# Two-layer pre-norm graph network on a 4096-node adjacency matrix

A Trainium2 kernel in raw Bass, and a series of changes to it. Each change is traced through the code, then its result is given.

The adjacency matrix is processed as 64 units, eight row groups by eight column groups, loaded by SP into `raw` and transposed by DVE into `kept`. For layer 0, DVE and ACT turn each tile into distance weights in `wt`, and PE multiplies them with `msg` into `acc0`. Each finished row group passes through `side` and `hid_t` for its residual, normalisation, degree sums and layer-1 `support`. Layer 1 uses a tile at once when its support is ready; otherwise the tile, unless it is (7, 7), is spilled to DRAM and reloaded by Pool for `mix_late`. Each engine runs a fixed program, and counted semaphores order the engines.

## The reference

~~~python
import numpy as np
import jax
import jax.numpy as jnp
def _softmax(x, axis=-1):
    return jax.nn.softmax(x, axis=axis)
def _gelu(x):
    return jax.nn.gelu(x, approximate=True)
def _silu(x):
    return jax.nn.silu(x)
def _sigmoid(x):
    return jax.nn.sigmoid(x)
def _layernorm(x, axis=-1, eps=1e-05):
    m = jnp.mean(x, axis=axis, keepdims=True)
    v = jnp.var(x, axis=axis, keepdims=True)
    return (x - m) / jnp.sqrt(v + eps)
def _scatter_add(tgt, idx, src, axis=0):
    return tgt.at[idx].add(src)
def _segment_sum(src, seg, n):
    return jax.ops.segment_sum(src, seg, n)
kernel_name = 'mk_adj_preln_d2_adj_r2_e70964'
def setup_inputs(seed: int=0):
    np.random.seed(seed)
    _w = jnp.asarray
    def _rec_inputs():
        import jax
        import jax.numpy as jnp
        _gk = jax.random.key(seed)
        x = -0.0005207 + 1.001 * jax.random.normal(jax.random.fold_in(_gk, 1), (4096, 128), jnp.float32)
        _a = jax.random.bernoulli(jax.random.fold_in(_gk, 2), 0.00195312, (4096, 4096))
        _a = jnp.logical_or(_a, jnp.swapaxes(_a, -1, -2))
        _a = jnp.logical_or(_a, jnp.eye(4096, dtype=bool))
        _af = _a.astype(jnp.float32)
        _af = _af * jax.random.uniform(jax.random.fold_in(_gk, 3), (4096, 4096), jnp.float32, 0.05, 2.05)
        adj = _af
        return (x, adj)
    x, adj = _rec_inputs()
    def _L0_gnn_setup():
        import jax, jax.numpy as jnp
        import numpy as np
        N = 4096
        D = 128
        CUTOFF = 1.0
        MU = 1.0
        SIGMA = 0.5
        def sensitivity(r, mu, sigma):
            return jnp.exp(-(1.0 / r - 1.0 / mu) ** 2 / (2.0 * sigma * sigma))
        key = jax.random.key(seed)
        k_z, k_d, k_w = jax.random.split(key, 3)
        z = jax.random.normal(k_z, (N, D), dtype=jnp.float32)
        dist_matrix = jax.random.uniform(k_d, (N, N), dtype=jnp.float32) * 2.0 + 0.05
        W = jax.random.normal(k_w, (D, D), dtype=jnp.float32)
        B = jnp.zeros((D,), dtype=jnp.float32)
        return {'z': z, 'dist_matrix': dist_matrix, 'W': W, 'B': B}
    _L0_gnn_all = _L0_gnn_setup()
    _L0_gnn_in = {k: v for k, v in _L0_gnn_all.items() if k in ('W', 'B')}
    del _L0_gnn_all
    def _L1_gnn_setup():
        import jax, jax.numpy as jnp
        import numpy as np
        N = 4096
        D_IN = 128
        D_OUT = 128
        key = jax.random.key(seed)
        k1, k2, k3 = jax.random.split(key, 3)
        x = jax.random.normal(k1, (N, D_IN), dtype=jnp.float32)
        adj = jax.random.uniform(k2, (N, N), dtype=jnp.float32)
        W = jax.random.normal(k3, (D_OUT, D_IN), dtype=jnp.float32) * (1.0 / np.sqrt(D_IN))
        return {'x': x, 'adj': adj, 'W': W}
    _L1_gnn_all = _L1_gnn_setup()
    _L1_gnn_in = {k: v for k, v in _L1_gnn_all.items() if k in ('W',)}
    del _L1_gnn_all
    return {'x': x, 'adj': adj, 'L0_gnn_W': _L0_gnn_in['W'], 'L0_gnn_B': _L0_gnn_in['B'], 'L1_gnn_W': _L1_gnn_in['W']}
def reference(x, adj, L0_gnn_W, L0_gnn_B, L1_gnn_W):
    import jax
    import jax.numpy as jnp
    def _L0_gnn_ref(z, dist_matrix, W, B):
        import jax, jax.numpy as jnp
        import numpy as np
        N = 4096
        D = 128
        CUTOFF = 1.0
        MU = 1.0
        SIGMA = 0.5
        def sensitivity(r, mu, sigma):
            return jnp.exp(-(1.0 / r - 1.0 / mu) ** 2 / (2.0 * sigma * sigma))
        msg = z @ W + B
        sens = sensitivity(dist_matrix, MU, SIGMA)
        weights = jnp.where(dist_matrix < CUTOFF, sens, 0.0)
        return weights @ msg
    def _L1_gnn_ref(x, adj, W):
        import jax, jax.numpy as jnp
        import numpy as np
        N = 4096
        D_IN = 128
        D_OUT = 128
        A_hat = adj + jnp.eye(adj.shape[0], dtype=adj.dtype)
        d_inv_sqrt = jnp.sum(A_hat, axis=1) ** (-0.5)
        A_norm = d_inv_sqrt[:, None] * A_hat * d_inv_sqrt[None, :]
        support = x @ W.T
        out = A_norm @ support
        return jax.nn.relu(out)
    h = jnp.maximum(_layernorm(x, axis=-1), 0.0)
    x = x + _L0_gnn_ref(h, adj, L0_gnn_W, L0_gnn_B)
    h = jnp.maximum(_layernorm(x, axis=-1), 0.0)
    x = x + _L1_gnn_ref(h, adj, L1_gnn_W)
    return x
_drawn_inputs = setup_inputs
def setup_inputs(seed=0):
    import zlib
    import numpy as np
    out = dict(_drawn_inputs(seed))
    spreads = {'L0_gnn_B': (0.0, 0.435)}
    factors = {}
    for name, (base, spread) in spreads.items():
        noise = np.random.default_rng([zlib.crc32(name.encode()), seed]).standard_normal(out[name].shape)
        drawn = base * np.exp(spread * noise) if base else spread * noise
        out[name] = jnp.asarray(drawn.astype(out[name].dtype))
    for name, factor in factors.items():
        out[name] = (out[name] * factor).astype(out[name].dtype)
    return out
~~~

## The kernel

This version passes the check below.

~~~python
from contextlib import ExitStack
import concourse.bass as bass
from concourse import mybir
P = 128
F32 = mybir.dt.float32
ALU = mybir.AluOpType
ACT = mybir.ActivationFunctionType
AX_X = mybir.AxisListType.X
EPS = 1e-5
CUTOFF = 1.0
LN_GUARD = 2.0 ** -30
G = 8
C4 = 4
Q = 4
B = 32
T = 4
RAW, KEPT, WTS, LATE = 3, 4, 5, 3
LAG = 3
PAIRS = G * C4
UNITS = 2 * PAIRS
ORDER = [[0, 1, 2, 3, 4, 5, 6, 7]]
for turn_row in range(1, G):
    young = turn_row - 1
    ORDER.append([c for c in range(G) if c // 2 != young // 2] + [young ^ 1, young])
def col(u):
    return ORDER[u // G][u % G]
def at_once(u):
    return col(u) < u // G
def spills(u):
    return col(u) >= u // G and (u // G, col(u)) != (G - 1, G - 1)
def spill_count(u):
    return sum(spills(v) for v in range(u % KEPT, u + 1, KEPT))
def once_count(u):
    return sum(at_once(v) for v in range(u + 1))
JOBS = {17: [(0, 0)], 25: [(0, 1)], 28: [(1, 1)],
        33: [(0, 2)], 35: [(1, 2)], 38: [(2, 2)],
        41: [(0, 3)], 43: [(1, 3)], 45: [(2, 3)], 47: [(3, 3)],
        48: [(0, 4)], 49: [(1, 4)], 51: [(2, 4)], 53: [(3, 4)], 55: [(4, 4)],
        56: [(1, 5)], 57: [(2, 5)], 59: [(3, 5)], 61: [(4, 5)], 63: [(5, 5)]}
TAIL = [(2, 6), (3, 6), (4, 6), (5, 6), (6, 6), (0, 5), (0, 6), (1, 6),
        (2, 7), (3, 7), (4, 7), (5, 7), (6, 7), (7, 7), (0, 7), (1, 7)]
IN_TURN = [job for u in sorted(JOBS) for job in JOBS[u]]
LOADED = IN_TURN + [job for job in TAIL if job != (G - 1, G - 1)]
ENDS = [r for r, c in TAIL if c == G - 1]
PE_SUMS = 3
def squared_by_dve(u):
    return u < PE_SUMS * G and u % 2 == 1
def dve_squares(u):
    return sum(squared_by_dve(v) for v in range(u + 1))
def act_squares(u):
    return sum(not squared_by_dve(v) for v in range(u + 1))
def first_job(u):
    return sum(len(JOBS[v]) for v in JOBS if v < u)
def late_slot(j):
    if j < len(IN_TURN):
        return j % LATE
    tail = [(len(IN_TURN) + i) % LATE for i in range(LATE)] + [LATE + i for i in range(2 * RAW)]
    return tail[(j - len(IN_TURN)) % len(tail)]
def slot_before(j):
    return max((i for i in range(j) if late_slot(i) == late_slot(j)), default=None)
def slot_count(j):
    return sum(late_slot(i) == late_slot(j) for i in range(j + 1))
def build(nc, x, adj, w0, b0, w1, out):
    N, D = x.shape
    NT = N // P
    ROWS = N // G
    W = N // (C4 * Q)
    ctx = ExitStack()
    with ctx:
        def sb(name, shape):
            return ctx.enter_context(nc.sbuf_tensor(name, shape, F32))
        def ps(name, shape):
            return ctx.enter_context(nc.psum_tensor(name, shape, F32))
        def sem(name):
            return ctx.enter_context(nc.semaphore(name))
        spill = nc.dram_tensor("adj_t_spill", [G, G, P, T * ROWS], F32, kind="Internal").ap()
        ident = sb("ident", [P, P])
        thirty_second = sb("thirty_second", [P, 1])
        quad_sum = sb("quad_sum", [P, Q, B])
        own_quad = sb("own_quad", [P, T, Q, C4])
        ones = sb("ones", [P, B])
        w0_sb = sb("w0_sb", [D, D])
        w1t = sb("w1t", [D, D])
        b_all = sb("b_all", [P, D])
        x1 = sb("x1", [P, NT, D])
        msg = sb("msg", [P, NT, D])
        support = sb("support", [P, NT, D])
        mixed = sb("mixed", [D, 2, ROWS])
        raw = sb("raw", [P, RAW, 16, W])
        kept = sb("kept", [P, KEPT, T, ROWS])
        late = sb("late", [P, LATE, T, ROWS])
        wt = sb("wt", [P, WTS, T, ROWS])
        x1t = sb("x1t", [D, ROWS])
        hid = sb("hid", [P, T, D])
        hid_t = sb("hid_t", [D, ROWS])
        bn = sb("bn", [P, 8, 6])
        mv = sb("mv", [P, NT, 2])
        var0 = sb("var0", [P, NT])
        rs0 = sb("rs0", [P, NT])
        tmp0 = sb("tmp0", [P, 8])
        bn1 = sb("bn1", [P, T, 6])
        mv1 = sb("mv1", [P, T, 2])
        rowpart = sb("rowpart", [P, 2, T, Q, C4])
        rowown = sb("rowown", [P, T, Q, C4])
        pows = sb("pows", [P, 2, T])
        inv = sb("inv", [P, 2, T])
        tmp1 = sb("tmp1", [P, 2, T])
        scale = sb("scale", [P, T])
        dinv = sb("dinv", [P, NT])
        ones_row = late[0:1, 0, 0, 0:P]
        b_row = late[0:1, 0, 0, P:P + D]
        w1_sb = late[:, 0, 1, 0:D]
        END_SLOT = (UNITS - 4) % KEPT
        mix_end = [kept[:, END_SLOT, i, :] for i in range(2)]
        fin = [kept[:, END_SLOT, 2 + i, :].rearrange("p (a d) -> p a d", a=T) for i in range(2)]
        acc0 = ps("acc0", [D, ROWS])
        side = ps("side", [P, ROWS])
        mix = [ps(f"mix{i}", [D, ROWS]) for i in range(6)]
        once_bank = mix + mix[0:2]
        tail_bank = [acc0, side] + mix[2:] + mix[0:2]
        turn_bank = [mix[2], mix[3]]
        msg_bank = [mix[4], mix[5]]
        sum_bank = [mix[0], mix[3], mix[4]]
        x_loaded = [sem(f"x_loaded{i}") for i in range(C4)]
        w_loaded = sem("w_loaded")
        raw_loaded = [sem(f"raw_loaded{i}") for i in range(RAW)]
        spilled = [sem(f"spilled{i}") for i in range(KEPT)]
        late_loaded = [sem(f"late_loaded{i}") for i in range(LATE + 2 * RAW)]
        out_written = [sem(f"out_written{i}") for i in range(2)]
        ident_zeroed = sem("ident_zeroed")
        ident_done = sem("ident_done")
        ones_done = sem("ones_done")
        quads_done = sem("quads_done")
        small_mm = sem("small_mm")
        small_copied = sem("small_copied")
        bn_done = sem("bn_done")
        mv_done = sem("mv_done")
        var_done = sem("var_done")
        rs_ln = sem("rs_ln")
        rs_exp = sem("rs_exp")
        rs_newton = sem("rs_newton")
        h0_done = sem("h0_done")
        h0_turned = sem("h0_turned")
        h0_t_done = sem("h0_t_done")
        m_multiplied = sem("m_multiplied")
        msg_done = sem("msg_done")
        turned = sem("turned")
        summed = sem("summed")
        cut_done = sem("cut_done")
        ln_done = sem("ln_done")
        inv_done = sem("inv_done")
        square_done = sem("square_done")
        quad_done = sem("quad_done")
        tiles_summed = sem("tiles_summed")
        sums_copied = sem("sums_copied")
        wt_done = sem("wt_done")
        acc0_done = sem("acc0_done")
        once_done = sem("once_done")
        late_done = sem("late_done")
        evicted = sem("evicted")
        quads_summed = sem("quads_summed")
        rows_owned = sem("rows_owned")
        rows_summed = sem("rows_summed")
        x1t_copied = sem("x1t_copied")
        x1_turned = sem("x1_turned")
        x1_done = sem("x1_done")
        stats_done = sem("stats_done")
        moments_done = sem("moments_done")
        hid_done = sem("hid_done")
        pows_done = sem("pows_done")
        pows_ln = sem("pows_ln")
        pows_exp = sem("pows_exp")
        newton = sem("newton")
        scale_done = sem("scale_done")
        hid_turned = sem("hid_turned")
        hid_t_done = sem("hid_t_done")
        sup_multiplied = sem("sup_multiplied")
        sup_done = sem("sup_done")
        mix_copied = sem("mix_copied")
        mix_added = sem("mix_added")
        mix_turned = sem("mix_turned")
        out_summed = sem("out_summed")
        out_relu = sem("out_relu")
        out_done = sem("out_done")
        adj_parts = adj.rearrange("(R e h i) (C q w) -> R h C q i e w", e=16, h=2, i=B, C=C4, q=Q)
        x_parts = x.rearrange("(C q k h i) d -> C h q i k d", C=C4, q=Q, k=T, h=2, i=B)
        out_parts = out.rearrange("(C q k h i) d -> C h q i k d", C=C4, q=Q, k=T, h=2, i=B)
        def late_tile(slot):
            if slot < LATE:
                return late[:, slot]
            half = (slot - LATE) % 2
            return raw[:, (slot - LATE) // 2, half * 8:half * 8 + 8].rearrange("p e w -> p (e w)").rearrange(
                "p (k i) -> p k i", k=T)
        def by_tile(t):
            return t.rearrange("d (q k i) -> d k q i", q=Q, k=T)
        def in_tiles(t):
            return t.rearrange("d (k q i) -> d k q i", k=T, q=Q)
        block = ctx.enter_context(nc.Block())
        @block.sync
        def _(sp):
            def load(n):
                g = n // C4
                if n >= RAW:
                    if n - RAW >= PE_SUMS * C4:
                        sp.wait_ge(summed, n - RAW + 1 - PE_SUMS * C4)
                    sp.wait_ge(turned, 2 * (n - RAW + 1))
                for e in range(0, 16, 4):
                    for q in (0, 2, 1, 3):
                        sp.dma_start(raw[q * B:(q + 1) * B, n % RAW, e:e + 4],
                                     adj_parts[g // 2, g % 2, col(2 * n) // 2, q, :, e:e + 4]
                                     ).then_inc(raw_loaded[n % RAW], 16)
            def load_x(c):
                for h in range(2):
                    for q in range(Q):
                        sp.dma_start(x1[q * B:(q + 1) * B, c * 8 + h * T:c * 8 + h * T + T],
                                     x_parts[c, h, q]).then_inc(x_loaded[c], 16)
            def store(u):
                sp.dma_start(spill[u // G, col(u)],
                             kept[:, u % KEPT].rearrange("p k i -> p (k i)")).then_inc(spilled[u % KEPT], 16)
            sp.dma_start(w0_sb[:], w0).then_inc(w_loaded, 16)
            sp.dma_start(w1_sb, w1).then_inc(w_loaded, 16)
            sp.dma_start(b_row, b0.rearrange("(a d) -> a d", a=1)).then_inc(w_loaded, 16)
            load_x(0)
            load(0)
            load_x(1)
            load(1)
            load_x(2)
            load_x(3)
            load(2)
            for u in range(UNITS):
                if spills(u):
                    sp.wait_ge(turned, u + 1)
                    store(u)
                if u % 2 == 1 and u // 2 + RAW < PAIRS:
                    load(u // 2 + RAW)
            for i, r in enumerate(ENDS):
                sp.wait_ge(out_done, i + 1)
                for q in range(Q):
                    sp.dma_start(out_parts[r // 2, r % 2, q],
                                 fin[i % 2][q * B:(q + 1) * B]).then_inc(out_written[i % 2], 16)
            for i in range(2):
                sp.wait_ge(out_written[i], 64 * (G // 2))
        @block.gpsimd
        def _(pool):
            nc.gpsimd.memset(ident[:], 0.0).then_inc(ident_zeroed, 1)
            nc.gpsimd.memset(ones_row, 1.0)
            nc.gpsimd.memset(ones[:], 1.0)
            nc.gpsimd.memset(thirty_second[:], 1.0 / B).then_inc(ones_done, 1)
            pool.wait_ge(ident_zeroed, 1)
            nc.gpsimd.affine_select(out=ident[:], in_=ident[:], compare_op=ALU.not_equal, fill=1.0, base=0,
                                    pattern=[[-1, P]], channel_multiplier=1).then_inc(ident_done, 1)
            for c in range(1, C4):
                pool.wait_ge(mv_done, c + 1)
                for a in range(c * 8, c * 8 + 8):
                    last = nc.gpsimd.tensor_scalar(support[:, a, :], x1[:, a, :], mv[:, a, 0:1], 0.0,
                                                   ALU.subtract, ALU.max)
                last.then_inc(h0_done, 1)
            for j, (r, c) in enumerate(LOADED):
                slot = late_slot(j)
                u = r * G + ORDER[r].index(c)
                before = slot_before(j)
                if before is not None:
                    pool.wait_ge(late_done, before + 1)
                elif slot >= LATE:
                    last_pair = max(n for n in range(PAIRS) if n % RAW == (slot - LATE) // 2)
                    pool.wait_ge(summed, last_pair + 1 - PE_SUMS * C4)
                    pool.wait_ge(turned, 2 * last_pair + 2)
                pool.wait_ge(spilled[u % KEPT], 16 * spill_count(u))
                pool.dma_start(late_tile(slot).rearrange("p k i -> p (k i)"),
                               spill[r, c]).then_inc(late_loaded[slot], 16)
        @block.tensor
        def _(pe):
            def turn_h0(c):
                pe.wait_ge(h0_done, c + 1)
                if c >= 1:
                    pe.wait_ge(h0_t_done, c)
                for a in range(8):
                    last = nc.tensor.transpose(turn_bank[a // 4][:, (a % 4) * P:(a % 4 + 1) * P],
                                               support[:, c * 8 + a, :], ident[:])
                last.then_inc(h0_turned, 1)
            def multiply_msg(c):
                pe.wait_ge(h0_t_done, c + 1)
                if c >= 1:
                    pe.wait_ge(msg_done, c)
                for a in range(8):
                    src = (hid_t, x1t)[a // 4]
                    last = nc.tensor.matmul(msg_bank[a // 4][:, (a % 4) * P:(a % 4 + 1) * P],
                                            src[:, (a % 4) * P:(a % 4 + 1) * P], w0_sb[:], start=True, stop=True)
                last.then_inc(m_multiplied, 1)
            def multiply_weights(u):
                first, last = u % G == 0, u % G == G - 1
                pe.wait_ge(wt_done, u + 1)
                if u < G and u % 2 == 0:
                    pe.wait_ge(msg_done, u // 2 + 1)
                if first and u >= G:
                    pe.wait_ge(x1t_copied, u // G)
                for k in range(T):
                    mm = nc.tensor.matmul(acc0[:], msg[:, col(u) * T + k, :], wt[:, u % WTS, k, :],
                                          start=(first and k == 0), stop=(last and k == T - 1))
                mm.then_inc(acc0_done, 1)
            def mix_once(u):
                g, c = u // G, col(u)
                pe.wait_ge(turned, u + 1)
                if c == g - 1:
                    pe.wait_ge(sup_done, g)
                first = [v for v in range(g * G, g * G + G) if at_once(v)][0] == u
                if first and g >= 6:
                    pe.wait_ge(evicted, g - 5)
                for k in range(T):
                    mm = nc.tensor.matmul(once_bank[g][:], support[:, c * T + k, :], kept[:, u % KEPT, k, :],
                                          start=(first and k == 0), stop=False)
                mm.then_inc(once_done, 1)
            def mix_late(j, bank, start, stop):
                r, c = LOADED[j]
                slot = late_slot(j)
                pe.wait_ge(late_loaded[slot], 16 * slot_count(j))
                for k in range(T):
                    mm = nc.tensor.matmul(bank[:], support[:, c * T + k, :], late_tile(slot)[:, k, :],
                                          start=(start and k == 0), stop=(stop and k == T - 1))
                mm.then_inc(late_done, 1)
            def sum_tiles(u):
                pe.wait_ge(turned, u + 1)
                bank = sum_bank[u // G]
                for k in range(T):
                    mm = nc.tensor.matmul(bank[k * B:(k + 1) * B, :], ones[:], kept[:, u % KEPT, k, :],
                                          start=(u % G == 0), stop=(u % G == G - 1))
                mm.then_inc(tiles_summed, 1)
            def turn_sums(g):
                pe.wait_ge(sums_copied, g + 1)
                for a in range(T):
                    mm = nc.tensor.matmul(side[:, a:a + 1], hid_t[:, a * P:(a + 1) * P], thirty_second[:],
                                          start=True, stop=True)
                mm.then_inc(quads_summed, 1)
            def sum_quads(g):
                pe.wait_ge(summed, C4 * (g + 1 - PE_SUMS))
                if g == PE_SUMS:
                    pe.wait_ge(quads_done, 2)
                nc.tensor.matmul(side[:, 0:T * Q * C4], quad_sum[:].rearrange("p q i -> p (q i)"),
                                 rowpart[:, g % 2].rearrange("p a q c -> p (a q c)"),
                                 start=True, stop=True).then_inc(quads_summed, 1)
            def turn_x1(g):
                pe.wait_ge(x1t_copied, g + 1)
                pe.wait_ge(rows_owned, g + 1)
                for a in range(T):
                    last = nc.tensor.transpose(side[:, a * P:(a + 1) * P], x1t[:, a * P:(a + 1) * P], ident[:])
                last.then_inc(x1_turned, 1)
            def turn_hid(g):
                pe.wait_ge(hid_done, g + 1)
                for a in range(T):
                    last = nc.tensor.transpose(side[:, a * P:(a + 1) * P], hid[:, a, :], ident[:])
                last.then_inc(hid_turned, 1)
            def multiply_support(g):
                pe.wait_ge(hid_t_done, g + 1)
                for a in range(T):
                    mm = nc.tensor.matmul(side[:, a * P:(a + 1) * P], hid_t[:, a * P:(a + 1) * P], w1t[:],
                                          start=True, stop=True)
                mm.then_inc(sup_multiplied, 1)
            pe.wait_ge(ident_done, 1)
            pe.wait_ge(ones_done, 1)
            pe.wait_ge(w_loaded, 48)
            nc.tensor.matmul(side[:, 0:D], ones_row, b_row, start=True, stop=True)
            nc.tensor.transpose(side[:, D:2 * D], w1_sb, ident[:]).then_inc(small_mm, 1)
            pe.wait_ge(small_copied, 1)
            for u in range(UNITS):
                g, idx = u // G, u % G
                if g == 0 and idx % 2 == 0:
                    turn_h0(idx // 2)
                    multiply_msg(idx // 2)
                if 1 <= g <= PE_SUMS and idx == 2:
                    turn_sums(g - 1)
                if g > PE_SUMS and idx == 1:
                    sum_quads(g - 1)
                if g < PE_SUMS:
                    sum_tiles(u)
                if at_once(u) and idx < G - 1 and not (g >= 6 and idx == 0):
                    mix_once(u)
                if g >= 1 and idx == 3:
                    turn_x1(g - 1)
                if g >= 1 and idx == 5:
                    turn_hid(g - 1)
                if u >= LAG:
                    multiply_weights(u - LAG)
                if g >= 1 and idx == 6:
                    multiply_support(g - 1)
                for i, (r, c) in enumerate(JOBS.get(u, [])):
                    mix_late(first_job(u) + i, mix[r], r == 0 and c == 0, (r, c) in ((0, 4), (1, 5)))
                if g >= 6 and idx == 0:
                    mix_once(u)
                if g >= 1 and idx == G - 1:
                    mix_once(u)
            def turn_out(i):
                r = ENDS[i]
                if r >= 2:
                    pe.wait_ge(mix_copied, i + 1)
                else:
                    pe.wait_ge(mix_added, i - 5)
                for a in range(T):
                    last = nc.tensor.transpose(tail_bank[r][:, a * P:(a + 1) * P], mix_end[i % 2][:, a * P:(a + 1) * P],
                                               ident[:])
                last.then_inc(mix_turned, 1)
            ended = 0
            loads = len(IN_TURN)
            for t, (r, c) in enumerate(TAIL):
                if t == 0:
                    sum_quads(G - 1)
                if t < LAG:
                    multiply_weights(UNITS - LAG + t)
                if t == 4:
                    turn_x1(G - 1)
                if t == 5:
                    turn_hid(G - 1)
                if t == 6:
                    multiply_support(G - 1)
                if (r, c) == (1, 6):
                    pe.wait_ge(sup_done, G)
                if c == G - 1 and r == 2:
                    pe.wait_ge(sup_done, G)
                if (r, c) == (G - 1, G - 1):
                    for k in range(T):
                        mm = nc.tensor.matmul(tail_bank[r][:], support[:, c * T + k, :],
                                              kept[:, (UNITS - 2) % KEPT, k, :], start=False, stop=(k == T - 1))
                    mm.then_inc(late_done, 1)
                else:
                    mix_late(loads, tail_bank[r], (r, c) in ((0, 5), (1, 6)), c == G - 1)
                    loads += 1
                if c == G - 1:
                    ended += 1
                    if ended >= 2:
                        turn_out(ended - 2)
            turn_out(G - 1)
        @block.scalar
        def _(act):
            def log(u):
                v = wt[:, u % WTS]
                act.wait_ge(cut_done, u + 1)
                nc.scalar.activation(v, v, ACT.Ln, bias=LN_GUARD).then_inc(ln_done, 1)
            def invert(u):
                v = wt[:, u % WTS]
                act.wait_ge(ln_done, u + 1)
                nc.scalar.activation(v, v, ACT.Exp, scale=-1.0).then_inc(inv_done, 1)
            def square(u):
                v = wt[:, u % WTS]
                act.wait_ge(inv_done, u + 1)
                nc.scalar.activation(v, v, ACT.Square, bias=-1.0).then_inc(square_done, 1)
            def weigh(u):
                v = wt[:, u % WTS]
                if squared_by_dve(u):
                    act.wait_ge(quad_done, dve_squares(u))
                    nc.scalar.activation(v, v, ACT.Exp, scale=-2.0, bias=-2.0).then_inc(wt_done, 1)
                else:
                    act.wait_ge(square_done, act_squares(u))
                    nc.scalar.activation(v, v, ACT.Exp, scale=-2.0).then_inc(wt_done, 1)
            def copy_sums(g):
                act.wait_ge(tiles_summed, G * (g + 1))
                if g == 0:
                    act.wait_ge(m_multiplied, C4)
                else:
                    act.wait_ge(sup_multiplied, g)
                nc.scalar.copy(in_tiles(hid_t[:]), by_tile(sum_bank[g][:])).then_inc(sums_copied, 1)
            def std_rows(c):
                v = slice(c * 8, c * 8 + 8)
                act.wait_ge(var_done, c + 1)
                nc.scalar.activation(rs0[:, v], var0[:, v], ACT.Ln).then_inc(rs_ln, 1)
                act.wait_ge(rs_ln, c + 1)
                nc.scalar.activation(rs0[:, v], rs0[:, v], ACT.Exp, scale=-0.5).then_inc(rs_exp, 1)
            def copy_h0(c):
                act.wait_ge(h0_turned, c + 1)
                if c >= 1:
                    act.wait_ge(m_multiplied, c)
                nc.scalar.copy(hid_t[:], turn_bank[0][:])
                nc.scalar.copy(x1t[:], turn_bank[1][:]).then_inc(h0_t_done, 1)
            def copy_x1t(g):
                act.wait_ge(acc0_done, (g + 1) * G)
                nc.scalar.copy(in_tiles(x1t[:]), by_tile(acc0[:])).then_inc(x1t_copied, 1)
            def log_pows(g):
                act.wait_ge(pows_done, g + 1)
                nc.scalar.activation(inv[:], pows[:], ACT.Ln).then_inc(pows_ln, 1)
            def exp_pows(g):
                act.wait_ge(pows_ln, g + 1)
                nc.scalar.activation(inv[:], inv[:], ACT.Exp, scale=-0.5).then_inc(pows_exp, 1)
            def copy_hid(g):
                act.wait_ge(hid_turned, g + 1)
                nc.scalar.copy(hid_t[:], side[:]).then_inc(hid_t_done, 1)
            def evict(r):
                act.wait_ge(late_done, IN_TURN.index((r, r + 4)) + 1)
                nc.scalar.copy(mixed[:, r], mix[r][:]).then_inc(evicted, 1)
            nc.scalar.preload_act_table_set("natural_log_exp_and_others")
            act.wait_ge(small_mm, 1)
            nc.scalar.copy(w1t[:], side[:, D:2 * D])
            nc.scalar.copy(b_all[:], side[:, 0:D]).then_inc(small_copied, 1)
            std_rows(0)
            copy_h0(0)
            for u in range(UNITS):
                g, idx = u // G, u % G
                log(u)
                if u >= 1 and not squared_by_dve(u - 1):
                    square(u - 1)
                if g >= 1 and idx == 4:
                    log_pows(g - 1)
                invert(u)
                if g >= 1 and idx == 2:
                    copy_x1t(g - 1)
                if u >= 1:
                    weigh(u - 1)
                if g == 0 and idx in (1, 3, 5):
                    std_rows((idx + 1) // 2)
                    copy_h0((idx + 1) // 2)
                if 1 <= g <= PE_SUMS and idx == 1:
                    copy_sums(g - 1)
                if g >= 6 and idx == 0:
                    evict(g - 6)
                if g >= 1 and idx == 4:
                    exp_pows(g - 1)
                    copy_hid(g - 1)
            square(UNITS - 1)
            weigh(UNITS - 1)
            copy_x1t(G - 1)
            log_pows(G - 1)
            copy_hid(G - 1)
            exp_pows(G - 1)
            for i, r in enumerate(ENDS):
                if r >= 2:
                    if i == 0:
                        act.wait_ge(once_done, once_count(UNITS - 1))
                    act.wait_ge(late_done, len(IN_TURN) + TAIL.index((r, G - 1)) + 1)
                    if i >= 2:
                        act.wait_ge(mix_turned, i - 1)
                    nc.scalar.copy(in_tiles(mix_end[i % 2]), by_tile(tail_bank[r][:])).then_inc(mix_copied, 1)
        @block.vector
        def _(dve):
            def turn(u):
                n, h = u // 2, col(u) % 2
                if u % 2 == 0:
                    dve.wait_ge(raw_loaded[n % RAW], 256 * (n // RAW + 1))
                if u >= KEPT:
                    v = u - KEPT
                    if spills(v):
                        dve.wait_ge(spilled[v % KEPT], 16 * spill_count(v))
                    if at_once(v):
                        dve.wait_ge(once_done, once_count(v))
                dst = kept[:, u % KEPT].rearrange("p k (e i) -> p e k i", i=B)
                src = raw[:, n % RAW].rearrange("p e (k h i) -> p e k h i", k=T, h=2)[:, :, :, h, :]
                nc.vector.transpose(dst, src).then_inc(turned, 1)
            def row_sum(n):
                g, jp = n // C4, n % C4
                if g >= PE_SUMS + 2 and jp == 0:
                    dve.wait_ge(quads_summed, g - 1)
                dst = rowpart[:, g % 2, :, :, jp].rearrange("p a q -> p q a")
                src = raw[:, n % RAW].rearrange("p (q a) w -> p q a w", q=Q)
                nc.vector.tensor_reduce(dst, src, AX_X, ALU.add).then_inc(summed, 1)
            def cut(u):
                v = kept[:, u % KEPT]
                dve.wait_ge(turned, u + 1)
                if u >= WTS:
                    dve.wait_ge(acc0_done, u - WTS + 1)
                nc.vector.scalar_tensor_tensor(out=wt[:, u % WTS], in0=v, scalar=CUTOFF, in1=v, op0=ALU.is_lt,
                                               op1=ALU.mult).then_inc(cut_done, 1)
            def quad(u):
                v = wt[:, u % WTS]
                dve.wait_ge(inv_done, u + 1)
                nc.vector.scalar_tensor_tensor(out=v, in0=v, scalar=-2.0, in1=v, op0=ALU.add,
                                               op1=ALU.mult).then_inc(quad_done, 1)
            def newton_step(y, a, tmp, done, before):
                nc.vector.tensor_tensor(tmp, y, y, ALU.mult).then_inc(done, 1)
                dve.wait_ge(done, before + 1)
                nc.vector.scalar_tensor_tensor(out=tmp, in0=tmp, scalar=-0.5, in1=a, op0=ALU.mult,
                                               op1=ALU.mult).then_inc(done, 1)
                dve.wait_ge(done, before + 2)
                nc.vector.scalar_tensor_tensor(out=y, in0=tmp, scalar=1.5, in1=y, op0=ALU.add,
                                               op1=ALU.mult).then_inc(done, 1)
            def take_moments(c):
                dve.wait_ge(x_loaded[c], 128)
                for a in range(8):
                    last = nc.vector.bn_stats(bn[:, a, :], x1[:, c * 8 + a, :])
                last.then_inc(bn_done, 1)
                dve.wait_ge(bn_done, c + 1)
                for a in range(8):
                    last = nc.vector.bn_aggr(mv[:, c * 8 + a, :], bn[:, a, :])
                last.then_inc(mv_done, 1)
                dve.wait_ge(mv_done, c + 1)
                nc.vector.tensor_scalar(var0[:, c * 8:c * 8 + 8], mv[:, c * 8:c * 8 + 8, 1], EPS, None,
                                        ALU.add).then_inc(var_done, 1)
                if c == 0:
                    for a in range(8):
                        last = nc.vector.tensor_scalar(support[:, a, :], x1[:, a, :], mv[:, a, 0:1], 0.0,
                                                       ALU.subtract, ALU.max)
                    last.then_inc(h0_done, 1)
            def invert_std(c):
                dve.wait_ge(rs_exp, c + 1)
                newton_step(rs0[:, c * 8:c * 8 + 8], var0[:, c * 8:c * 8 + 8], tmp0[:], rs_newton, 3 * c)
            def make_msg(c):
                dve.wait_ge(m_multiplied, c + 1)
                dve.wait_ge(rs_newton, 3 * c + 3)
                if c == 0:
                    dve.wait_ge(small_copied, 1)
                for a in range(8):
                    n = c * 8 + a
                    last = nc.vector.scalar_tensor_tensor(out=msg[:, n, :],
                                                          in0=msg_bank[a // 4][:, (a % 4) * P:(a % 4 + 1) * P],
                                                          scalar=rs0[:, n:n + 1], in1=b_all[:], op0=ALU.mult,
                                                          op1=ALU.add)
                last.then_inc(msg_done, 1)
            def make_quads():
                dve.wait_ge(ident_done, 1)
                quads = ident[:].rearrange("p (q i) -> p q i", q=Q)
                for q in range(Q):
                    nc.vector.tensor_reduce(quad_sum[:, q], ident[:].rearrange("p (q i) -> p i q", q=Q), AX_X, ALU.add)
                for a in range(T):
                    for c in range(C4):
                        last = nc.vector.tensor_reduce(own_quad[:, a, :, c:c + 1], quads, AX_X, ALU.add)
                last.then_inc(quads_done, 2)
            def own_rows(g):
                dve.wait_ge(quads_summed, g + 1)
                if g >= 1:
                    dve.wait_ge(newton, 3 * g)
                if g < PE_SUMS:
                    nc.vector.tensor_copy(pows[:, 0, :], side[:, 0:T]).then_inc(rows_owned, 1)
                    dve.wait_ge(rows_owned, g + 1)
                    return
                if g == PE_SUMS:
                    dve.wait_ge(quads_done, 2)
                nc.vector.tensor_tensor(rowown[:], side[:, 0:T * Q * C4].rearrange("p (a q c) -> p a q c", a=T, q=Q),
                                        own_quad[:], ALU.mult).then_inc(rows_owned, 1)
                dve.wait_ge(rows_owned, g + 1)
                nc.vector.tensor_reduce(pows[:, 0, :], rowown[:].rearrange("p a q c -> p a (q c)"), AX_X,
                                        ALU.add).then_inc(rows_summed, 1)
            def make_x1(g):
                rows = x1[:, g * T:(g + 1) * T, :]
                dve.wait_ge(x1_turned, g + 1)
                nc.vector.tensor_tensor(rows, side[:].rearrange("p (a d) -> p a d", a=T), rows,
                                        ALU.add).then_inc(x1_done, 1)
                dve.wait_ge(x1_done, g + 1)
                for a in range(T):
                    last = nc.vector.bn_stats(bn1[:, a, :], x1[:, g * T + a, :])
                last.then_inc(stats_done, 1)
                dve.wait_ge(stats_done, g + 1)
                for a in range(T):
                    last = nc.vector.bn_aggr(mv1[:, a, :], bn1[:, a, :])
                last.then_inc(moments_done, 1)
                dve.wait_ge(moments_done, g + 1)
                for a in range(T):
                    last = nc.vector.tensor_scalar(hid[:, a, :], x1[:, g * T + a, :], mv1[:, a, 0:1], 0.0,
                                                   ALU.subtract, ALU.max)
                last.then_inc(hid_done, 1)
                if g >= PE_SUMS:
                    dve.wait_ge(rows_summed, g + 1 - PE_SUMS)
                nc.vector.tensor_scalar(pows[:, 0, :], pows[:, 0, :], 1.0, None, ALU.add)
                nc.vector.tensor_scalar(pows[:, 1, :], mv1[:, :, 1], EPS, None, ALU.add).then_inc(pows_done, 1)
            def make_support(g):
                dve.wait_ge(pows_exp, g + 1)
                newton_step(inv[:], pows[:], tmp1[:], newton, g * 3)
                dve.wait_ge(newton, g * 3 + 3)
                nc.vector.tensor_copy(dinv[:, g * T:(g + 1) * T], inv[:, 0, :])
                nc.vector.tensor_tensor(scale[:], inv[:, 0, :], inv[:, 1, :], ALU.mult).then_inc(scale_done, 1)
                dve.wait_ge(scale_done, g + 1)
                dve.wait_ge(sup_multiplied, g + 1)
                for a in range(T):
                    last = nc.vector.tensor_scalar(support[:, g * T + a, :], side[:, a * P:(a + 1) * P],
                                                   scale[:, a:a + 1], None, ALU.mult)
                last.then_inc(sup_done, 1)
            take_moments(0)
            for u in range(UNITS):
                g, idx = u // G, u % G
                turn(u)
                if g < PE_SUMS:
                    cut(u)
                    if u >= 1 and squared_by_dve(u - 1):
                        quad(u - 1)
                elif u >= 1 and squared_by_dve(u - 1):
                    quad(u - 1)
                if idx % 2 == 1 and g >= PE_SUMS:
                    row_sum(u // 2)
                if g == 0 and idx % 2 == 0:
                    invert_std(idx // 2)
                    if idx < 6:
                        take_moments(idx // 2 + 1)
                    if idx == 2:
                        make_quads()
                elif g == 0:
                    make_msg(idx // 2)
                if g >= 1 and idx == 3:
                    own_rows(g - 1)
                if g >= PE_SUMS:
                    cut(u)
                if g >= 1 and idx == 4:
                    make_x1(g - 1)
                if g >= 1 and idx == 7:
                    make_support(g - 1)
            own_rows(G - 1)
            make_x1(G - 1)
            make_support(G - 1)
            def finish(i):
                r = ENDS[i]
                rows = slice(r * T, r * T + T)
                dve.wait_ge(mix_turned, i + 1)
                if i >= 2:
                    dve.wait_ge(out_written[i % 2], 64 * (i // 2))
                nc.vector.tensor_tensor(fin[i % 2], tail_bank[r][:].rearrange("p (a d) -> p a d", a=T),
                                        support[:, rows, :], ALU.add).then_inc(out_summed, 1)
                dve.wait_ge(out_summed, i + 1)
                for a in range(T):
                    last = nc.vector.tensor_scalar(fin[i % 2][:, a, :], fin[i % 2][:, a, :],
                                                   dinv[:, r * T + a:r * T + a + 1], 0.0, ALU.mult, ALU.max)
                last.then_inc(out_relu, 1)
                dve.wait_ge(out_relu, i + 1)
                nc.vector.tensor_tensor(fin[i % 2], fin[i % 2], x1[:, rows, :], ALU.add).then_inc(out_done, 1)
            def add_mixed(i):
                r = ENDS[i]
                dve.wait_ge(late_done, len(IN_TURN) + TAIL.index((r, G - 1)) + 1)
                dve.wait_ge(mix_turned, i - 1)
                dve.wait_ge(evicted, 2)
                nc.vector.tensor_tensor(in_tiles(mix_end[i % 2]), by_tile(tail_bank[r][:]), by_tile(mixed[:, r]),
                                        ALU.add).then_inc(mix_added, 1)
            for i, r in enumerate(ENDS):
                if r < 2:
                    add_mixed(i)
                if i >= 1:
                    finish(i - 1)
            finish(G - 1)
_INS = ["x", "adj", "L0_gnn_W", "L0_gnn_B", "L1_gnn_W"]
def kernel(**inputs):
    import numpy as _np
    import concourse.bacc as _bacc
    from concourse import mybir as _mybir
    from concourse.bass_utils import run_bass_kernel_spmd as _run
    nc = _bacc.Bacc("TRN2", target_bir_lowering=False, num_devices=1)
    arrays, args = {}, []
    for name in _INS:
        a = _np.ascontiguousarray(inputs[name])
        arrays[f"in_{name}_dram"] = a
        args.append(nc.dram_tensor(f"in_{name}_dram", a.shape, _mybir.dt.from_np(a.dtype), kind="ExternalInput").ap())
    shape = inputs["x"].shape
    args.append(nc.dram_tensor("out_0_dram", shape, _mybir.dt.float32, kind="ExternalOutput").ap())
    build(nc, *args)
    r = _run(nc, [arrays], core_ids=[0])
    return r.results[0]["out_0_dram"]
~~~

## The check

Each version is built for the chip and then run in the instruction-level simulator with its race detector on. The run must end, and the outputs must be finite and agree with the reference within bounds. A version can fail by a data race (a PSUM bank conflict among them), a semaphore race, a deadlock, NaN or inf, wrong values, a read of memory that it has not written, or a refusal by the build. The simulator fills memory that was never written with NaN and refuses most reads of bytes that still belong to an earlier tile.

## Change 1, to the kernel above

~~~diff
--- before.py
+++ after.py
@@ -15,7 +15,7 @@
 B = 32
 T = 4
 RAW, KEPT, WTS, LATE = 3, 4, 5, 3
-LAG = 3
+LAG = 2
 PAIRS = G * C4
 UNITS = 2 * PAIRS
 ORDER = [[0, 1, 2, 3, 4, 5, 6, 7]]
@@ -44,7 +44,12 @@
 ENDS = [r for r, c in TAIL if c == G - 1]
 PE_SUMS = 3
 def squared_by_dve(u):
-    return u < PE_SUMS * G and u % 2 == 1
+    return u < PE_SUMS * G and u % (4 if u < G else 2) == (3 if u < G else 1)
+EARLY_TURNS = 5
+STEPS = {"own_rows": (2, 3), "copy_x1t": (1, 2), "turn_x1": (2, 3), "make_x1": (3, 4), "copy_hid": (3, 4),
+         "turn_hid": (4, 5), "multiply_support": (5, 6), "make_support": (5, 7), "sum_quads": (1, 1)}
+def step_at(g, idx, name):
+    return g >= 1 and idx == STEPS[name][g >= EARLY_TURNS]
 def dve_squares(u):
     return sum(squared_by_dve(v) for v in range(u + 1))
 def act_squares(u):
@@ -314,6 +319,7 @@
                 r, c = LOADED[j]
                 slot = late_slot(j)
                 pe.wait_ge(late_loaded[slot], 16 * slot_count(j))
+                pe.wait_ge(sup_done, c + 1)
                 for k in range(T):
                     mm = nc.tensor.matmul(bank[:], support[:, c * T + k, :], late_tile(slot)[:, k, :],
                                           start=(start and k == 0), stop=(stop and k == T - 1))
@@ -366,22 +372,22 @@
                 if g == 0 and idx % 2 == 0:
                     turn_h0(idx // 2)
                     multiply_msg(idx // 2)
-                if 1 <= g <= PE_SUMS and idx == 2:
-                    turn_sums(g - 1)
-                if g > PE_SUMS and idx == 1:
+                if g > PE_SUMS and step_at(g, idx, "sum_quads"):
                     sum_quads(g - 1)
+                if step_at(g, idx, "turn_hid"):
+                    turn_hid(g - 1)
+                if step_at(g, idx, "multiply_support"):
+                    multiply_support(g - 1)
                 if g < PE_SUMS:
                     sum_tiles(u)
                 if at_once(u) and idx < G - 1 and not (g >= 6 and idx == 0):
                     mix_once(u)
-                if g >= 1 and idx == 3:
+                if 1 <= g <= PE_SUMS and step_at(g, idx, "sum_quads"):
+                    turn_sums(g - 1)
+                if step_at(g, idx, "turn_x1"):
                     turn_x1(g - 1)
-                if g >= 1 and idx == 5:
-                    turn_hid(g - 1)
                 if u >= LAG:
                     multiply_weights(u - LAG)
-                if g >= 1 and idx == 6:
-                    multiply_support(g - 1)
                 for i, (r, c) in enumerate(JOBS.get(u, [])):
                     mix_late(first_job(u) + i, mix[r], r == 0 and c == 0, (r, c) in ((0, 4), (1, 5)))
                 if g >= 6 and idx == 0:
@@ -405,15 +411,13 @@
                     sum_quads(G - 1)
                 if t < LAG:
                     multiply_weights(UNITS - LAG + t)
-                if t == 4:
+                if t == 3:
                     turn_x1(G - 1)
                 if t == 5:
                     turn_hid(G - 1)
                 if t == 6:
                     multiply_support(G - 1)
                 if (r, c) == (1, 6):
-                    pe.wait_ge(sup_done, G)
-                if c == G - 1 and r == 2:
                     pe.wait_ge(sup_done, G)
                 if (r, c) == (G - 1, G - 1):
                     for k in range(T):
@@ -495,23 +499,22 @@
                 log(u)
                 if u >= 1 and not squared_by_dve(u - 1):
                     square(u - 1)
-                if g >= 1 and idx == 4:
-                    log_pows(g - 1)
                 invert(u)
-                if g >= 1 and idx == 2:
+                if step_at(g, idx, "copy_x1t"):
                     copy_x1t(g - 1)
                 if u >= 1:
                     weigh(u - 1)
                 if g == 0 and idx in (1, 3, 5):
                     std_rows((idx + 1) // 2)
                     copy_h0((idx + 1) // 2)
-                if 1 <= g <= PE_SUMS and idx == 1:
+                if 1 <= g <= PE_SUMS and idx == 0:
                     copy_sums(g - 1)
                 if g >= 6 and idx == 0:
                     evict(g - 6)
-                if g >= 1 and idx == 4:
+                if step_at(g, idx, "copy_hid"):
+                    log_pows(g - 1)
+                    copy_hid(g - 1)
                     exp_pows(g - 1)
-                    copy_hid(g - 1)
             square(UNITS - 1)
             weigh(UNITS - 1)
             copy_x1t(G - 1)
@@ -659,6 +662,7 @@
                                                    scale[:, a:a + 1], None, ALU.mult)
                 last.then_inc(sup_done, 1)
             take_moments(0)
+            make_quads()
             for u in range(UNITS):
                 g, idx = u // G, u % G
                 turn(u)
@@ -674,17 +678,15 @@
                     invert_std(idx // 2)
                     if idx < 6:
                         take_moments(idx // 2 + 1)
-                    if idx == 2:
-                        make_quads()
                 elif g == 0:
                     make_msg(idx // 2)
-                if g >= 1 and idx == 3:
-                    own_rows(g - 1)
                 if g >= PE_SUMS:
                     cut(u)
-                if g >= 1 and idx == 4:
+                if step_at(g, idx, "own_rows"):
+                    own_rows(g - 1)
+                if step_at(g, idx, "make_x1"):
                     make_x1(g - 1)
-                if g >= 1 and idx == 7:
+                if step_at(g, idx, "make_support"):
                     make_support(g - 1)
             own_rows(G - 1)
             make_x1(G - 1)
~~~

The change sets LAG to 2, reassigns some squares, reschedules the row-group steps through STEPS, makes mix_late wait on sup_done, and moves make_quads before the loop. Two things are to be checked: whether the waits on x1t_copied, hid_done and hid_turned form no cycle across the engines' new program orders, and whether each write to side and hid_t follows the last read of their earlier contents.

LAG is 2, so PE's unit 8g+1 runs `multiply_weights(u - LAG)` for unit 8g-1 and brings acc0_done to 8g. Its weights come from ACT's unit 8g. `copy_x1t(g - 1)` awaits exactly 8g, and `turn_x1(g - 1)` stands at idx 2 or 3, behind that matmul. make_x1, at idx 3 or 4, then gives hid_done. turn_hid opens PE's next unit while ACT waits in copy_hid; PE's units before it need weights only up to weigh(8g+1), or weigh(8g+2) from group 5 on, which ACT has already issued. No circle closes. In the tail, turn_x1(7) at t = 3 follows multiply_weights(63) at t = 1.

On `side`, turn_x1 waits rows_owned, turn_hid waits hid_done, and multiply_support waits hid_t_done. The next group's sums follow mix_once at idx 7, which waits for the sup_done of the last make_support.

On `hid_t`, copy_sums waits for the previous multiply_support, or for m_multiplied 4 the first time. copy_hid waits hid_turned, which PE raises after turn_sums and after the previous multiply_support; the Trainium skill's TensorE page states that matmuls complete in program order.

Verdict: it passes the check.

Result: the version passed the check.

## Change 2, on top of change 1

~~~diff
--- before.py
+++ after.py
@@ -32,11 +32,11 @@
     return sum(spills(v) for v in range(u % KEPT, u + 1, KEPT))
 def once_count(u):
     return sum(at_once(v) for v in range(u + 1))
-JOBS = {17: [(0, 0)], 25: [(0, 1)], 28: [(1, 1)],
-        33: [(0, 2)], 35: [(1, 2)], 38: [(2, 2)],
-        41: [(0, 3)], 43: [(1, 3)], 45: [(2, 3)], 47: [(3, 3)],
-        48: [(0, 4)], 49: [(1, 4)], 51: [(2, 4)], 53: [(3, 4)], 55: [(4, 4)],
-        56: [(1, 5)], 57: [(2, 5)], 59: [(3, 5)], 61: [(4, 5)], 63: [(5, 5)]}
+JOBS = {15: [(0, 0)], 22: [(0, 1)], 23: [(1, 1)],
+        30: [(0, 2)], 31: [(1, 2)], 33: [(2, 2)],
+        38: [(0, 3)], 39: [(1, 3)], 41: [(2, 3)], 43: [(3, 3)],
+        46: [(0, 4)], 47: [(1, 4)], 49: [(2, 4)], 51: [(3, 4)], 53: [(4, 4)],
+        55: [(1, 5)], 57: [(2, 5)], 59: [(3, 5)], 61: [(4, 5)], 63: [(5, 5)]}
 TAIL = [(2, 6), (3, 6), (4, 6), (5, 6), (6, 6), (0, 5), (0, 6), (1, 6),
         (2, 7), (3, 7), (4, 7), (5, 7), (6, 7), (7, 7), (0, 7), (1, 7)]
 IN_TURN = [job for u in sorted(JOBS) for job in JOBS[u]]
~~~

The change moves most entries of JOBS to earlier units, keeping the jobs and their sequence. Two things are to be checked: whether each mix_late can obtain its late_loaded and sup_done counts without blocking work that produces them, and whether the banks mix[0] and mix[1] are started, completed and copied by evict before rows 6 and 7 reuse them.

make_support for columns 0 to 3 runs in DVE units 13, 21, 29 and 37; the first jobs of those columns are at PE units 15, 22, 30 and 38. Columns 4 and 5 finish at the end of DVE units 47 and 55, while `(0, 4)` stops PE in unit 46 and `(1, 5)` in unit 55. To finish unit 47, DVE needs mix_once(43), acc0_done at 43 from PE's unit 44, pows_exp from ACT's unit 44, and multiply_support(4), which PE issues earlier in unit 46. Unit 55 needs multiply_support(5) from unit 54. Each load for JOBS awaits a spill and, from the fourth on, the job three places earlier; the closest spill is `(1, 1)`, stored from unit 14 for unit 23. All counts are reachable.

mix[0] starts with `(0, 0)` at unit 15, after turn_sums(0) awaited sums_copied, and stops with `(0, 4)`, eleventh in IN_TURN. evict(0) awaits late_done 11, and mix_once(48) awaits evicted 1. mix[1] starts in mix_once(15) and stops with `(1, 5)`, sixteenth; evict(1) awaits 16, and mix_once(56) awaits evicted 2.

Verdict: it passes the check.

Result: the version passed the check.

## Change 3, to the kernel above

~~~diff
--- before.py
+++ after.py
@@ -44,7 +44,12 @@
 ENDS = [r for r, c in TAIL if c == G - 1]
 PE_SUMS = 3
 def squared_by_dve(u):
-    return u < PE_SUMS * G and u % 2 == 1
+    return u < PE_SUMS * G and u % (4 if u < G else 2) == (3 if u < G else 1)
+EARLY_TURNS = 5
+STEPS = {"own_rows": (2, 3), "copy_x1t": (1, 2), "turn_x1": (2, 3), "make_x1": (3, 4), "copy_hid": (3, 4),
+         "turn_hid": (4, 5), "multiply_support": (5, 6), "make_support": (5, 7), "sum_quads": (1, 1)}
+def step_at(g, idx, name):
+    return g >= 1 and idx == STEPS[name][g >= EARLY_TURNS]
 def dve_squares(u):
     return sum(squared_by_dve(v) for v in range(u + 1))
 def act_squares(u):
@@ -314,6 +319,7 @@
                 r, c = LOADED[j]
                 slot = late_slot(j)
                 pe.wait_ge(late_loaded[slot], 16 * slot_count(j))
+                pe.wait_ge(sup_done, c + 1)
                 for k in range(T):
                     mm = nc.tensor.matmul(bank[:], support[:, c * T + k, :], late_tile(slot)[:, k, :],
                                           start=(start and k == 0), stop=(stop and k == T - 1))
~~~

The change gives DVE fewer squares in the first row group, makes mix_late wait on sup_done, and defines STEPS and step_at without calling them. Two things are to be checked: whether square and quad together process each unit once with square_done and quad_done counts matching weigh's waits, and whether each sup_done count awaited in mix_late is reachable before PE must proceed.

squared_by_dve now holds for units 3 and 7, then for the eight odd units 9 to 23: ten in all, leaving ACT 54. DVE's unit u calls quad(u - 1) exactly where the test is true; quad(23) is reached at unit 24 through the `elif`. ACT's unit u calls square(u - 1) where the test is false, and square(63) stands after the loop. weigh takes its branch from the same test and awaits `dve_squares(u)` or `act_squares(u)`: weigh(1) needs square_done 2, weigh(3) quad_done 1, weigh(7) quad_done 2. quad(3) needs inv_done 4 from ACT's unit 3, before weigh(3) in unit 4. Every unit is squared once, with matching counts and bias.

The entries of JOBS for columns 0 to 5 begin at units 17, 25, 33, 41, 48 and 56. mix_once at units 15, 23, 31, 39, 47 and 55 has c == g - 1 and already waited for sup_done 1 to 6; unit 63 waited for 7. Column 7 starts at t = 8, after `(1, 6)` waited for G. Each wait in mix_late asks for a count PE has already seen.

Verdict: it passes the check.

Result: the version passed the check.

## Change 4, on top of change 2

~~~diff
--- before.py
+++ after.py
@@ -499,15 +499,17 @@
                 log(u)
                 if u >= 1 and not squared_by_dve(u - 1):
                     square(u - 1)
+                if g >= 1 and idx == 4:
+                    log_pows(g - 1)
                 invert(u)
-                if step_at(g, idx, "copy_x1t"):
+                if g >= 1 and idx == 2:
                     copy_x1t(g - 1)
                 if u >= 1:
                     weigh(u - 1)
                 if g == 0 and idx in (1, 3, 5):
                     std_rows((idx + 1) // 2)
                     copy_h0((idx + 1) // 2)
-                if 1 <= g <= PE_SUMS and idx == 0:
+                if 1 <= g <= PE_SUMS and idx == 1:
                     copy_sums(g - 1)
                 if g >= 6 and idx == 0:
                     evict(g - 6)
~~~

The change adds a log_pows call at idx 4 beside the one in the copy_hid step, and moves copy_x1t to idx 2 and copy_sums to idx 1. Two things are to be checked: whether inv goes through log_pows, exp_pows and newton_step once per group in that order, and whether turn_sums and turn_x1 can obtain sums_copied and x1t_copied without a cyclic wait.

The copy_hid step falls at idx 3 for groups 1 to 4. In unit 11 ACT therefore issues log_pows(0), copy_hid(0) and exp_pows(0), whose Exp writes `inv` and raises pows_exp. In unit 12 the added line issues log_pows(0) again. Its Ln writes `inv` after `act.wait_ge(pows_done, g + 1)`, a count already met. Only DVE's make_support waits on pows_exp; log(12), issued between them, waits for cut(12), which depends on nothing after log_pows(0). Nothing orders the Ln write after the Exp write, and the Trainium skill's ScalarE page says consecutive ACTIVATEs overlap. Even in order, newton_step could start from a logarithm, since pows_exp already reads 1.

At the second place, copy_sums(0) in ACT's unit 9 needs tiles_summed 8 and m_multiplied 4, both past. turn_sums(0) then frees multiply_weights(7), and copy_x1t(0) in unit 10 receives acc0_done 8. No circle forms.

A second fault is that pows_ln rises twice per group, so exp_pows(1) would pass early; that is unit 19. The unordered writes of `inv` come first, in unit 12.

Verdict: it fails with a data race.

Result: the version failed with a data race.

~~~text
RaceCondition: Single-core race (core 0)
WRITE(inv) without proper synchronization with prior op WRITE(inv) which is Activation instruction #66, but this WRITE is only synchronized with Activation instructions through #64.
Prior Instruction I-2130 : ACT Activation wait:S[pows_ln]>=1 out=[dt.float32@inv_set:[[8, 128], [1, 8]]] in=[dt.float32@inv_set:[[8, 128], [1, 8]], 0, -0.5, 0] func=ActivationFunctionType.Exp  update:S[pows_exp]++1
Current Instruction I-2134 : ACT Activation wait:S[pows_done]>=1 out=[dt.float32@inv_set:[[8, 128], [1, 8]]] in=[dt.float32@pows_set:[[8, 128], [1, 8]], 0, 1, 0] func=ActivationFunctionType.Ln  update:S[pows_ln]++1
~~~

## Change 5, on top of change 2

~~~diff
--- before.py
+++ after.py
@@ -319,7 +319,6 @@
                 r, c = LOADED[j]
                 slot = late_slot(j)
                 pe.wait_ge(late_loaded[slot], 16 * slot_count(j))
-                pe.wait_ge(sup_done, c + 1)
                 for k in range(T):
                     mm = nc.tensor.matmul(bank[:], support[:, c * T + k, :], late_tile(slot)[:, k, :],
                                           start=(start and k == 0), stop=(stop and k == T - 1))
~~~

The change removes the sup_done wait from mix_late, leaving its late_loaded wait. Two things are to be checked: whether every entry of JOBS, such as (0, 2) at unit 30 and (0, 4) at unit 46, is otherwise ordered after the make_support that writes its support tiles, and whether the TAIL jobs of column 7 are ordered after make_support(G - 1).

`(0, 2)` is fourth in IN_TURN, in slot 0, issued in PE's unit 30. Its remaining wait, on late_loaded, counts a DMA of unit 2's spilled tile. The matmul reads support tiles 8 to 11, which make_support(2) writes in DVE's unit 29, after cut(29). At units 15 and 22 sum_tiles, called while g < 3, waits for the same unit's `turned`, past make_support in units 13 and 21. Unit 30 has g = 3 and column 3, so neither sum_tiles nor mix_once runs.

What PE holds is wt_done 29 from multiply_weights(28). weigh(28) follows log(29) on ACT, and log(29) waits for cut(29). The chain ends there; the newton steps, `scale` and the four support writes come after it. `pe.wait_ge(sup_done, g)` for g = 3 stands in mix_once(31), behind this read. `(0, 4)` at unit 46 has the same fault, since make_support(4) is in DVE's unit 47, but unit 30 comes first.

Column 7 starts at t = 8, after `(1, 6)` waited for sup_done G, and is ordered. The read of `support` for `(0, 2)` is not, and can return layer-0 activations.

Verdict: it fails with a data race.

Result: the version failed with a data race.

~~~text
RaceCondition: Single-core race (core 0)
READ(support) without proper synchronization with prior op WRITE(support) which is DVE instruction #285, but this READ is only synchronized with DVE instructions through #279.
Prior Instruction I-3049 : DVE TensorScalarPtr wait:S[sup_multiplied]>=3 out=[dt.float32@support_set+1024:[[4096, 128], [1, 128]]] in=[dt.float32@side_set:[[512, 128], [1, 128]], dt.float32@scale_set:[[4, 128], [1, 1]]] op0=AluOpType.mult reverse0=False op1=AluOpType.bypass reverse1=False apply_transpose=False is_tensor_scalar_addr=False is_scalar_tensor_tensor=False is_tensor_tensor_scan=False negate_second_output=False 
[cut]
~~~

## Change 6, on top of change 2

~~~diff
--- before.py
+++ after.py
@@ -319,7 +319,6 @@
                 r, c = LOADED[j]
                 slot = late_slot(j)
                 pe.wait_ge(late_loaded[slot], 16 * slot_count(j))
-                pe.wait_ge(sup_done, c + 1)
                 for k in range(T):
                     mm = nc.tensor.matmul(bank[:], support[:, c * T + k, :], late_tile(slot)[:, k, :],
                                           start=(start and k == 0), stop=(stop and k == T - 1))
@@ -418,6 +417,8 @@
                 if t == 6:
                     multiply_support(G - 1)
                 if (r, c) == (1, 6):
+                    pe.wait_ge(sup_done, G)
+                if c == G - 1 and r == 2:
                     pe.wait_ge(sup_done, G)
                 if (r, c) == (G - 1, G - 1):
                     for k in range(T):
~~~

The change removes the sup_done wait from mix_late and adds a wait for sup_done at G before the TAIL job (2, 7). Two things are to be checked: whether the waits remaining in PE's tail order every column 7 read of support after make_support(G - 1), and whether each JOBS entry in the unit loop reads support only after its column's make_support has finished.

In TAIL, `(1, 6)` is at t = 7 and waits for sup_done G; `(2, 7)` at t = 8 now waits for the same count, and the other column 7 entries follow it in PE's program. multiply_support(7), at t = 6, comes before both waits, so make_support(7) can finish. Every column 7 read is ordered.

In the unit loop, mix_late keeps only its late_loaded wait, which says nothing about its column's make_support. Column 2's tiles of `support`, 8 to 11, are written by make_support(2) at the end of DVE's unit 29. The first job on them is `(0, 2)` in PE's unit 30. Row group 3 calls no sum_tiles, and unit 30 has column 3, which is not at_once. PE's newest tie to DVE is multiply_weights(28): weigh(28) stands behind log(29) on ACT, which awaits cut(29). DVE issues cut(29) before make_support(2).

The wait on sup_done 3 belongs to mix_once(31), after the job. DVE's scaling into `support` and PE's matmul from it are thus unordered, and `mix[0]` can accumulate the scratch that Pool wrote there for layer 0.

Verdict: it fails with a data race.

Result: the version failed with a data race.

~~~text
RaceCondition: Single-core race (core 0)
READ(support) without proper synchronization with prior op WRITE(support) which is DVE instruction #285, but this READ is only synchronized with DVE instructions through #279.
Prior Instruction I-3050 : DVE TensorScalarPtr wait:S[sup_multiplied]>=3 out=[dt.float32@support_set+1024:[[4096, 128], [1, 128]]] in=[dt.float32@side_set:[[512, 128], [1, 128]], dt.float32@scale_set:[[4, 128], [1, 1]]] op0=AluOpType.mult reverse0=False op1=AluOpType.bypass reverse1=False apply_transpose=False is_tensor_scalar_addr=False is_scalar_tensor_tensor=False is_tensor_tensor_scan=False negate_second_output=False 
[cut]
~~~

## Change 7, on top of change 2

~~~diff
--- before.py
+++ after.py
@@ -15,7 +15,7 @@
 B = 32
 T = 4
 RAW, KEPT, WTS, LATE = 3, 4, 5, 3
-LAG = 2
+LAG = 3
 PAIRS = G * C4
 UNITS = 2 * PAIRS
 ORDER = [[0, 1, 2, 3, 4, 5, 6, 7]]
@@ -372,12 +372,10 @@
                 if g == 0 and idx % 2 == 0:
                     turn_h0(idx // 2)
                     multiply_msg(idx // 2)
-                if g > PE_SUMS and step_at(g, idx, "sum_quads"):
+                if 1 <= g <= PE_SUMS and idx == 2:
+                    turn_sums(g - 1)
+                if g > PE_SUMS and idx == 1:
                     sum_quads(g - 1)
-                if step_at(g, idx, "turn_hid"):
-                    turn_hid(g - 1)
-                if step_at(g, idx, "multiply_support"):
-                    multiply_support(g - 1)
                 if g < PE_SUMS:
                     sum_tiles(u)
                 if at_once(u) and idx < G - 1 and not (g >= 6 and idx == 0):
~~~

The change sets LAG to 3 and, in PE's unit loop, replaces the first sum_quads, turn_hid and multiply_support calls with turn_sums at idx 2 and sum_quads at idx 1. Two things are to be checked: whether hid_turned, sup_multiplied and quads_summed receive one increment per group when awaited, and whether turn_x1 can obtain x1t_copied given where multiply_weights(u - LAG) completes acc0.

The new line runs turn_sums(0) at idx 2, and the later line under `step_at(g, idx, "sum_quads")` still runs it at idx 1. quads_summed therefore rises once in PE's unit 9 and again in unit 10. own_rows(0), in DVE's unit 10, awaits 1 and reads `side[:, 0:T]`. The first pass satisfies it, while the second pass, after multiply_weights(6), writes the same columns of `side`; its own wait, sums_copied 1, is already met. DVE reaches that read: cut(10) needs acc0_done 6, and quad(9) needs inv_done 10, which precedes copy_x1t(0) on ACT. Nothing orders PE's second write against the read in one bank. The Trainium skill's PSUM page calls this a collision that can return wrong data.

Two later faults follow. turn_x1(0) in unit 10 awaits x1t_copied; copy_x1t(0) awaits acc0_done 8; with LAG at 3, multiply_weights(7) stands behind turn_x1(0) in that unit, so the count stays at 7. turn_hid and multiply_support have also left the unit loop. The read of `side` is met first, because the second turn_sums precedes that stop.

Verdict: it fails with a data race.

Result: the version failed with a data race.

~~~text
PsumBankConflict: PSUM bank conflict (core 0): DVE READ(side) and the earlier PE WRITE(side) both use PSUM bank 1, partitions 0-31, and nothing orders them: the earlier instruction is PE instruction #142 and engine DVE is only synchronized with PE instructions through #134. Two engines may not access one 2048-byte PSUM bank within the same 32-partition quadrant at the same time, reads included and whether or not their bytes overlap (here partitions 0-127 on PE and 0-127 on DVE): the bank is one single-ported RAM per partition and the hardware does not arbitrate. On trn2 the NEFF runs to completion and NRT reports TRAINIUM_NC_ERROR_TYPE_PSUM_COLLISION (NRT_EXEC_COMPLETED_WITH_ERR, code 1004), a colliding read can return corrupted data and a colliding Activation or DVE write is mostly dropped; measured for every pairing of a PE write, an Activation read or write and a DVE read or write in one block, clean across quadrants and across banks. Order the two with a semaphore wait, or put them on different banks. (neuron-cc's scheduler fences such pairs, in a pass concourse does not run; Tile serializes the accesses to each PSUM bank.)
[cut]
~~~
